# A change to a kernel

A Trainium2 kernel in Tile. Each change is traced through the code before it is run; then its result is given, and at the end why.

## The inputs

From the reference program:

~~~python
kernel_name = 'mk_decoder_preln_d1_seqx_r4_683c66'
~~~

The reference program's inputs, by name, type and shape:

~~~text
x: float32 [32, 128, 256]
ctx_1024: float32 [32, 128, 256]
L0_attn_Wq: float32 [256, 256]
L0_attn_bq: float32 [256]
L0_attn_Wk: float32 [256, 256]
L0_attn_bk: float32 [256]
L0_attn_Wv: float32 [256, 256]
L0_attn_bv: float32 [256]
L0_attn_Wo: float32 [256, 256]
L0_attn_bo: float32 [256]
L0_xattn_Wq: float32 [256, 256]
L0_xattn_Wk: float32 [256, 256]
L0_xattn_Wv: float32 [256, 256]
L0_ffn_w1_w: float32 [1024, 256]
L0_ffn_w1_s: float32 [1024]
L0_ffn_w2_w: float32 [1024, 256]
L0_ffn_w2_s: float32 [1024]
L0_ffn_h1_w: float32 [1024, 1024]
L0_ffn_h1_s: float32 [1024]
L0_ffn_h2_w: float32 [1024, 1024]
L0_ffn_h2_s: float32 [1024]
L0_ffn_w3_w: float32 [256, 1024]
L0_ffn_w3_s: float32 [256]
~~~

## The kernel

This version passes the check below. Lines that stand in the diff are not repeated here, as marked.

~~~python
from contextlib import ExitStack
import concourse.bass as bass
import concourse.tile as tile
from concourse import mybir
from concourse.bass import ts
# ... lines 6 to 11 stand in the diff
AX = mybir.AxisListType
PSUM = bass.MemoryType.PSUM
P = 128
B, S, D = 32, 128, 256
H, HD = 16, 16
HID = 1024
DC = D // P
HC = HID // P
# ... lines 20 to 29 stand in the diff
    + [(4, k, D) for k in range(HC)]
)
QK_SCALE = 0.25
@with_exitstack
def decoder_block_kernel(
    ctx: ExitStack,
    tc: tile.TileContext,
    x: bass.AP,
    ctxT: bass.AP,
    wattn: bass.AP,
    w1T: bass.AP,
    w2T: bass.AP,
    h1T: bass.AP,
    h2T: bass.AP,
    w3T: bass.AP,
    cols: bass.AP,
    rows: bass.AP,
    out: bass.AP,
):
    nc = tc.nc
    const = ctx.enter_context(tc.tile_pool(name="const", bufs=1))
    xpool = ctx.enter_context(tc.tile_pool(name="xpool", bufs=1))
    small = ctx.enter_context(tc.tile_pool(name="small", bufs=4))
    ident = const.tile([P, P], F32, name="ident")
# ... lines 54 to 125 stand in the diff
        nc.sync.dma_start(
            out=stage[:, :width], in_=(w1T, w2T, h1T, h2T, w3T)[which][ts(k, P), :]
        )
        high = dst[:, k, :]
        nc.gpsimd.tensor_copy(high, stage[:, :width])
        nc.vector.scalar_tensor_tensor(
# ... lines 132 to 177 stand in the diff
                rden.unsqueeze(2).to_broadcast([P, H, HD]),
# ... lines 179 to 314 stand in the diff
            high = hid.tile([P, TB], F32R, tag="high", name=f"{name}h", bufs=16)
            low = hid.tile([P, TB], F32R, tag="low", name=f"{name}l", bufs=16)
# ... lines 317 to 322 stand in the diff
                for part in range(2):
                    nc.tensor.matmul(
                        pp,
                        lhsT=w[:, k, ts(c, P)],
                        rhs=parts[part],
                        start=(k == 0 and part == 0),
                        stop=(k == len(src) - 1 and part == 1),
                    )
            return pp
        def gelu_layer(w, src, c_scale):
            res = []
            for c in range(HC):
                t = hid.tile([P, TB], F32, tag="h", name="hg", bufs=3)
                nc.scalar.activation(
                    t, hidden(w, src, c), AF.Gelu, scale=col[:, c_scale + c : c_scale + c + 1]
                )
# ... lines 339 to 346 stand in the diff
                nc.scalar.activation(
                    sil, hidden(W1, xs3, c), AF.Silu, scale=col[:, C_W1 + c : C_W1 + c + 1]
                )
                t = hid.tile([P, TB], F32, tag="h", name="hs", bufs=3)
                nc.vector.scalar_tensor_tensor(
                    t, hidden(W2, xs3, c), col[:, C_W2 + c : C_W2 + c + 1], sil, ALU.mult, ALU.mult
                )
                h.append(split(t, "s"))
            h = gelu_layer(H1, h, C_H1)
            h = gelu_layer(H2, h, C_H2)
            for j in range(NB):
                b = blk * NB + j
                py = ps_f.tile([P, TB], F32, tag="mm", name="py")
                for k in range(HC):
                    for part in range(2):
                        nc.tensor.matmul(
                            py[:, :D],
                            lhsT=h[k][part][:, ts(j, S)],
                            rhs=W3[:, k, :],
                            start=(k == 0 and part == 0),
                            stop=(k == HC - 1 and part == 1),
                        )
                y = hid.tile([P, D], F32, tag="y", name="y", bufs=2)
                nc.vector.tensor_tensor(y, py[:, :D], row[:, 2, :], ALU.mult)
                nc.gpsimd.tensor_tensor(y, y, batch(b), ALU.add)
                nc.sync.dma_start(out=out[b], in_=y)
        count = small.tile([P, 1], F32, tag="count", name="count", bufs=1)
        nc.vector.tensor_reduce(count, flags, AX.X, ALU.add)
        ones = small.tile([P, 1], F32, tag="ones", name="ones", bufs=1)
        nc.gpsimd.memset(ones, 1.0)
        pc = ps_f.tile([P, TB], F32, tag="mm", name="pc")
        nc.tensor.matmul(pc[0:1, 0:1], lhsT=count, rhs=ones, start=True, stop=True)
        inexact = const.tile([1, 1], mybir.dt.int32, name="inexact")
        nc.vector.tensor_scalar(inexact, pc[0:1, 0:1], 0.0, None, ALU.is_gt)
    n_inexact = nc.values_load(
        inexact[0:1, 0:1], min_val=0, max_val=1, skip_runtime_bounds_check_because="it is 0 or 1"
    )
    with tc.If(n_inexact > 0):
        with tc.tile_pool(name="wg", bufs=1) as wg, tc.tile_pool(name="hig", bufs=2) as hig, tc.tile_pool(
            name="ps_g", bufs=8, space=PSUM
        ) as ps_g:
            full = []
            for w in (w1T, w2T, h1T, h2T, w3T):
                t = wg.tile([P, w.shape[0] // P, w.shape[1]], F32, name=f"G{len(full)}")
                nc.sync.dma_start(out=t, in_=w.rearrange("(c p) o -> p c o", p=P))
                full.append(t)
            def product(w, src, c):
                pp = ps_g.tile([P, TB], F32, tag="mm", name="pg")
                for k, t in enumerate(src):
                    nc.tensor.matmul(
                        pp[:, :S], lhsT=w[:, k, ts(c, P)], rhs=t, start=(k == 0), stop=(k == len(src) - 1)
                    )
                return pp[:, :S]
            def layer(make):
                res = []
                for c in range(HC):
                    t = hig.tile([P, S], F32, tag="gh", name="gh", bufs=20)
                    make(t, c)
                    res.append(t)
                return res
# ... lines 407 to 413 stand in the diff
                    pt = ps_g.tile([P, TB], F32, tag="mm", name="gpt")
                    nc.tensor.transpose(pt[:, :S], xn[:, ts(c, P)], ident)
                    t = hig.tile([P, S], F32, tag="xT", name="gxT", bufs=4)
                    nc.scalar.copy(t, pt[:, :S])
                    h.append(t)
                def gated(t, c):
                    sil = hig.tile([P, S], F32, tag="gs", name="gs")
                    nc.scalar.activation(
                        sil, product(full[0], h, c), AF.Silu, scale=col[:, C_W1 + c : C_W1 + c + 1]
                    )
                    nc.vector.scalar_tensor_tensor(
                        t, product(full[1], h, c), col[:, C_W2 + c : C_W2 + c + 1], sil, ALU.mult, ALU.mult
                    )
                h = layer(gated)
                for w, c_scale in ((full[2], C_H1), (full[3], C_H2)):
                    h = layer(
                        lambda t, c: nc.scalar.activation(
                            t, product(w, h, c), AF.Gelu, scale=col[:, c_scale + c : c_scale + c + 1]
                        )
                    )
                py = ps_g.tile([P, TB], F32, tag="mm", name="pgy")
                for k in range(HC):
                    nc.tensor.matmul(
                        py[:, :D], lhsT=h[k], rhs=full[4][:, k, :], start=(k == 0), stop=(k == HC - 1)
                    )
                y = hig.tile([P, D], F32, tag="gy", name="gy")
                nc.vector.tensor_tensor(y, py[:, :D], row[:, 2, :], ALU.mult)
                nc.gpsimd.tensor_tensor(y, y, batch(b), ALU.add)
                nc.sync.dma_start(out=out[b], in_=y)
def kernel(**inputs):
    import numpy as np
    import concourse.bacc as bacc
    from concourse.bass_utils import run_bass_kernel_spmd as run
    a = {k: np.asarray(v) for k, v in inputs.items()}
    def columns(v):
        return v.reshape(-1, P).T
# ... lines 450 to 461 stand in the diff
                )
            ]
        ),
        "w1T": a["L0_ffn_w1_w"].T,
        "w2T": a["L0_ffn_w2_w"].T,
        "h1T": a["L0_ffn_h1_w"].T,
        "h2T": a["L0_ffn_h2_w"].T,
        "w3T": a["L0_ffn_w3_w"].T,
# ... lines 470 to 476 stand in the diff
                )
            ],
            axis=1,
        ),
        "rows": np.stack([a["L0_attn_bv"], a["L0_attn_bo"], a["L0_ffn_w3_s"]]),
    }
    nc = bacc.Bacc("TRN2", target_bir_lowering=False, num_devices=1)
    ins, args = {}, []
    for name, v in arrays.items():
        v = np.ascontiguousarray(v)
        ins[f"in_{name}_dram"] = v
        args.append(
            nc.dram_tensor(f"in_{name}_dram", v.shape, mybir.dt.from_np(v.dtype), kind="ExternalInput").ap()
        )
    args.append(nc.dram_tensor("out_0_dram", (B, S, D), F32, kind="ExternalOutput").ap())
    with tile.TileContext(nc) as tc:
        decoder_block_kernel(tc, *args)
    r = run(nc, [ins], core_ids=[0])
    return r.results[0]["out_0_dram"]
~~~

## The check

Each version is built for the chip and then run in the instruction-level simulator with its race detector on. The run must end, and the outputs must be finite and agree with the reference within bounds. A version can fail by a data race, a semaphore race, a deadlock, NaN or inf, wrong values, a read of memory that it has not written, or a refusal by the build. The simulator fills memory that was never written with NaN and refuses most reads of bytes that still belong to an earlier tile. Tile gives a tile its slot at its first write; tiles of one tag take their slots in the order in which the code first writes them, while other ready work may be reordered; a deadlock over slots is found when the kernel is built. The race detector takes semaphore waits and drains, with what follows from them, as order. Queue order serves between TensorE's matmuls and transposes, except in the row-tile case below; on another engine it does not order a compute instruction's write after an earlier compute instruction's read, whatever the distance. It also counts as data races, when nothing orders them, two engines on one PSUM bank and 32-partition quadrant, reads included; two matmuls from different row tiles of one tiling mode into one bank and quadrant; and two Pool instructions in which different Q7 cores both read or both write the same 16 partitions, the cores being counted from each operand's start partition. A wait on an engine's compute instruction covers its earlier compute instructions. Most reads of SBUF or PSUM bytes last written under another tensor's name are refused, padding included.

## Change 1, to the kernel above

~~~diff
--- before.py
+++ after.py
@@ -6,6 +6,7 @@
 from concourse.masks import make_identity, make_upper_triangular
 from concourse._compat import with_exitstack
 F32 = mybir.dt.float32
+I32 = mybir.dt.int32
 F32R = mybir.dt.float32r
 AF = mybir.ActivationFunctionType
 ALU = mybir.AluOpType
@@ -20,10 +21,13 @@
 NB = 4
 TB = NB * S
 NBLK = B // NB
+NPAIR = B // 2
+SKEW = 3
 G = 4
-VW = HD + 1
+VW = 2 * HD
 LN_EPS = 1e-5
 ATTN_EPS = 1e-6
+RSQRT_SEED = 1597463007.0
 FFN_SLICES = (
     [(m, k, HID) for m in (0, 1) for k in range(DC)]
     + [(m, k, HID) for m in (2, 3) for k in range(HC)]
@@ -54,72 +58,20 @@
     make_identity(nc, ident)
     causal = const.tile([P, P], F32, name="causal")
     make_upper_triangular(nc, causal, val=1.0, diag=True)
-    eps = const.tile([P, 1], F32, name="eps")
-    nc.gpsimd.memset(eps, LN_EPS)
     col = const.tile([P, cols.shape[1]], F32, name="col")
     nc.scalar.dma_start(out=col, in_=cols)
     C_PAR, C_PARS, C_BQ, C_BK, C_W1, C_W2, C_H1, C_H2 = 0, 2, 4, 6, 8, 16, 24, 32
     row = const.tile([P, 3, D], F32, name="row")
     nc.scalar.dma_start(out=row, in_=rows.partition_broadcast(P))
-    xs = [xpool.tile([P, NB, D], F32, tag=f"x{n}", name=f"x{n}") for n in range(NBLK)]
+    xs = [xpool.tile([P, 2, D], F32, tag=f"x{n}", name=f"x{n}") for n in range(NPAIR)]
     def batch(b):
-        return xs[b // NB][:, b % NB, :]
-    def stats(mv, b):
-        st = small.tile([P, 6], F32, tag="st", name="st")
-        nc.vector.bn_stats(out=st, in_=batch(b))
-        nc.vector.bn_aggr(out=mv[:, b, :], in_=st)
-    def inverse_deviation(mv, rstd, b0, b1):
-        nc.scalar.activation(rstd[:, b0:b1], mv[:, b0:b1, 1], AF.Sqrt, bias=eps)
-        nc.vector.reciprocal(rstd[:, b0:b1], rstd[:, b0:b1])
-    def normed(ln, mv, rstd, blk):
-        xns = []
-        for j in range(NB):
-            b = blk * NB + j
-            xn = ln.tile([P, D], F32, tag="xn", name="xn", bufs=4)
-            nc.vector.tensor_scalar(
-                xn, batch(b), mv[:, b, 0:1], rstd[:, b : b + 1], ALU.subtract, ALU.mult
-            )
-            xns.append(xn)
-        return xns
-    def transposed(ps, xns, c):
-        pt = ps.tile([P, TB], F32, tag="mm", name="pt")
-        for j in range(NB):
-            nc.tensor.transpose(pt[:, ts(j, S)], xns[j][:, ts(c, P)], ident)
-        return pt
-    def normed_transposed(ps, ln, mv, rstd, blk):
-        xnT = ln.tile([P, DC, TB], F32, tag="xnT", name="xnT")
-        xns = normed(ln, mv, rstd, blk)
-        for c in range(DC):
-            nc.scalar.copy(xnT[:, c, :], transposed(ps, xns, c))
-        return xnT
-    def project(ps, w, src, c):
-        pp = ps.tile([P, TB], F32, tag="mm", name="pp")
-        for d in range(DC):
-            nc.tensor.matmul(
-                pp, lhsT=w[:, d, ts(c, P)], rhs=src[:, d, :], start=(d == 0), stop=(d == DC - 1)
-            )
-        return pp
-    def token_major(ps, w, src, j):
-        pp = ps.tile([P, TB], F32, tag="mm", name="pv")
-        for d in range(DC):
-            nc.tensor.matmul(
-                pp[:, :D], lhsT=src[:, d, ts(j, S)], rhs=w[:, d, :], start=(d == 0), stop=(d == DC - 1)
-            )
-        return pp[:, :D]
-    def slot(h):
-        c, g, e = h // 8, (h % 8) // 2, h % 2
-        return g, 2 * c + e
-    mv1 = const.tile([P, B, 2], F32, name="mv1")
-    rstd1 = const.tile([P, B], F32, name="rstd1")
-    mv2 = const.tile([P, B, 2], F32, name="mv2")
-    rstd2 = const.tile([P, B], F32, name="rstd2")
-    mv3 = const.tile([P, B, 2], F32, name="mv3")
-    rstd3 = const.tile([P, B], F32, name="rstd3")
-    W1, W2, H1 = (
-        const.tile([P, w.shape[0] // P, w.shape[1]], F32R, name=n)
-        for n, w in (("W1", w1T), ("W2", w2T), ("H1", h1T))
+        return xs[b // 2][:, b % 2, :]
+    W1, W2 = (
+        const.tile([P, w.shape[0] // P, w.shape[1]], F32R, name=n) for n, w in (("W1", w1T), ("W2", w2T))
     )
     flags = const.tile([P, len(FFN_SLICES)], F32, name="flags")
+    nmean3 = const.tile([P, B], F32, name="nmean3")
+    rstd3 = const.tile([P, B], F32, name="rstd3")
     def load_exact(stages, n, dst):
         which, k, width = FFN_SLICES[n]
         stage = stages.tile([P, HID], F32, tag="stage", name="stage")
@@ -132,46 +84,138 @@
             stage[:, :width], stage[:, :width], 1.0, high.bitcast(F32), ALU.mult, ALU.not_equal,
             accum_out=flags[:, n : n + 1],
         )
-    with tc.tile_pool(name="wa", bufs=1) as wa, tc.tile_pool(name="ln", bufs=2) as ln, tc.tile_pool(
-        name="stages", bufs=2
-    ) as stages, tc.tile_pool(
-        name="qk", bufs=2
-    ) as qkp, tc.tile_pool(name="att", bufs=2) as att, tc.tile_pool(
-        name="ps_mm", bufs=4, space=PSUM
-    ) as ps_mm, tc.tile_pool(name="ps_sc", bufs=1, space=PSUM) as ps_sc:
+    def pair_stats(n, nmean, rstd):
+        mv = small.tile([P, 2, 2], F32, tag="mv", name="mv")
+        for j in range(2):
+            st = small.tile([P, 6], F32, tag="st", name="st")
+            nc.vector.bn_stats(out=st, in_=xs[n][:, j, :])
+            nc.vector.bn_aggr(out=mv[:, j, :], in_=st)
+        nc.gpsimd.tensor_scalar(nmean, mv[:, :, 0], -1.0, None, ALU.mult)
+        v = small.tile([P, 2], F32, tag="v", name="v")
+        nc.vector.tensor_scalar(v, mv[:, :, 1], LN_EPS, None, ALU.add)
+        nc.vector.tensor_scalar(rstd.bitcast(I32), v.bitcast(I32), -0.5, RSQRT_SEED, ALU.mult, ALU.add)
+        hv = small.tile([P, 2], F32, tag="hv", name="hv")
+        nc.gpsimd.tensor_scalar(hv, v, -0.5, None, ALU.mult)
+        t = small.tile([P, 2], F32, tag="t", name="t")
+        for _ in range(4):
+            nc.gpsimd.tensor_tensor(t, rstd, rstd, ALU.mult)
+            nc.gpsimd.tensor_tensor(t, t, hv, ALU.mult)
+            nc.gpsimd.tensor_scalar(t, t, 1.5, None, ALU.add)
+            nc.gpsimd.tensor_tensor(rstd, rstd, t, ALU.mult)
+    with ExitStack() as pools, tc.manual_schedule(engines={mybir.EngineType.PE}):
+        pool = lambda name, bufs, **kw: pools.enter_context(tc.tile_pool(name=name, bufs=bufs, **kw))
+        wa, att, stages = pool("wa", 1), pool("att", 2), pool("stages", 2)
+        ps_s = pool("ps_s", 1, space=PSUM)
+        ps_m = pool("ps_m", 4, space=PSUM)
         W = wa.tile([P, 7, DC, D], F32, name="W")
-        nc.sync.dma_start(out=xs[0], in_=x[0:NB].rearrange("b s d -> s b d"))
-        for n in range(7):
-            nc.sync.dma_start(out=W[:, n], in_=wattn[n].rearrange("(c p) o -> p c o", p=P))
-            if n + 1 < NBLK:
-                nc.sync.dma_start(
-                    out=xs[n + 1], in_=x[(n + 1) * NB : (n + 2) * NB].rearrange("b s d -> s b d")
-                )
+        order = (1, 0, 2, 3, 5, 4, 6)
+        loads = iter(range(NPAIR))
+        def load_x(count):
+            for n, _ in zip(loads, range(count)):
+                nc.sync.dma_start(out=xs[n], in_=x[2 * n : 2 * n + 2].rearrange("b s d -> s b d"))
+        load_x(1)
+        for n in order:
+            nc.scalar.dma_start(out=W[:, n], in_=wattn[n].rearrange("(c p) o -> p c o", p=P))
+            load_x(2)
+        load_x(NPAIR)
         WQ, WK, WV, WO, XQ, XK, XV = (W[:, n] for n in range(7))
-        def values_tile():
-            v = att.tile([P, H, VW], F32, tag="v", name="v", bufs=3)
-            nc.gpsimd.memset(v[:, :, HD:VW], 1.0)
-            return v
-        def weighted_values(weights, v):
-            po = ps_mm.tile([P, TB], F32, tag="mm", name="po")
-            for h in range(H):
-                g, k = slot(h)
+        va, vb = [], []
+        for n in range(2):
+            for vs, name in ((va, "va"), (vb, "vb")):
+                v = wa.tile([P, 2, H, VW], F32, name=f"{name}{n}")
+                nc.gpsimd.memset(v, 1.0)
+                vs.append(v)
+        zs = []
+        for n in range(2):
+            z = wa.tile([P, G, 32], F32, name=f"z{n}")
+            nc.gpsimd.memset(z, 0.0)
+            zs.append(z)
+        sel = wa.tile([P, 4], F32, name="sel")
+        nc.vector.tensor_reduce(
+            sel, ident.rearrange("p (g u i) -> p i g u", g=G, i=4)[:, :, :, 0:2], AX.XY, ALU.add
+        )
+        ones = wa.tile([P, P], F32R, name="ones")
+        nc.vector.tensor_scalar(ones, ident, 0.0, 1.0, ALU.mult, ALU.add)
+        def bank(name):
+            return ps_m.tile([P, 4, S], F32, tag="m", name=name)
+        def scores_banks(name):
+            return [ps_s.tile([P, 2, 4, S], F32, tag=f"s{u}", name=f"{name}{u}") for u in range(2)]
+        def normed_pair(n, nmean, rstd, tag):
+            xns = []
+            for j in range(2):
+                xn = att.tile([P, D], F32, tag=tag, name=tag, bufs=4)
+                nc.gpsimd.tensor_scalar(
+                    xn, xs[n][:, j, :], nmean[:, j : j + 1], rstd[:, j : j + 1], ALU.add, ALU.mult
+                )
+                xns.append(xn)
+            return xns
+        def transposed_pair(xns, tag):
+            pt = bank("pt").rearrange("p a s -> p (a s)").rearrange("p (c j s) -> p c j s", c=DC, j=2)
+            for j in range(2):
+                for c in range(DC):
+                    nc.tensor.transpose(pt[:, c, j, :], xns[j][:, ts(c, P)], ident)
+            xT = att.tile([P, DC, 2 * S], F32, tag=tag, name=tag)
+            nc.scalar.copy(xT.rearrange("p c t -> p (c t)"), pt.rearrange("p c j s -> p (c j s)"))
+            return xT
+        def project(w, src):
+            pp = bank("pp").rearrange("p a s -> p (a s)").rearrange("p (c t) -> p c t", c=DC)
+            for c in range(DC):
+                for d in range(DC):
+                    nc.tensor.matmul(
+                        pp[:, c, :], lhsT=w[:, d, ts(c, P)], rhs=src[:, d, :], start=(d == 0), stop=(d == DC - 1)
+                    )
+            return pp
+        def token_major(pp, w, src):
+            for d in range(DC):
+                nc.tensor.matmul(pp, lhsT=src[:, d, :], rhs=w[:, d, :], start=(d == 0), stop=(d == DC - 1))
+            return pp
+        def values(w, src):
+            pp = bank("pv").rearrange("p a s -> p (a s)").rearrange("p (j o) -> p j o", j=2)
+            for j in range(2):
+                token_major(pp[:, j, :], w, src[:, :, ts(j, S)])
+            return pp.rearrange("p j (h e) -> p j h e", e=HD)
+        def masked(src, c0, tag):
+            two = att.tile([P, DC, 2, 2 * S], F32, tag=tag, name=tag)
+            for par in range(2):
+                nc.gpsimd.tensor_scalar(
+                    two[:, :, par, :], src, col[:, c0 + par : c0 + par + 1], None, ALU.mult
+                )
+            return two
+        def scores(sc, loaded, streamed, j, c, start, stop):
+            for g in range(G):
                 nc.tensor.matmul(
-                    po[:, h * VW : (h + 1) * VW],
-                    lhsT=weights[g][:, k, :],
-                    rhs=v[:, h, :],
-                    start=True,
-                    stop=True,
-                )
-            return po[:, : H * VW].rearrange("p (h w) -> p h w", w=VW)
-        def divided(po, add):
+                    sc[g // 2][:, g % 2, 2 * c : 2 * c + 2, :],
+                    lhsT=loaded[32 * g : 32 * g + 32, c, ts(j, S)],
+                    rhs=streamed[32 * g : 32 * g + 32, c, :, ts(j, S)],
+                    start=start,
+                    stop=stop,
+                )
+        def weighted(weights, v, tag):
+            pf = bank("pf")
+            for i in range(4):
+                for g in range(G):
+                    nc.tensor.matmul(
+                        pf[32 * g : 32 * g + 32, i, :],
+                        lhsT=v[:, 4 * i + g, :],
+                        rhs=weights[g // 2][:, g % 2, i, :],
+                        start=True,
+                        stop=True,
+                    )
+            f = att.tile([P, 4, S], F32, tag=tag, name=tag)
+            nc.scalar.copy(f, pf)
+            return f
+        def divided(f, add, tag):
+            po = bank("po")
+            for i in range(4):
+                nc.tensor.transpose(po[:, i, :], f[:, i, :], ident)
+            po = po.rearrange("p i (g w) -> p (i g) w", w=VW)
             rden = small.tile([P, H], F32, tag="rden", name="rden")
             if add:
                 nc.vector.tensor_scalar(rden, po[:, :, HD], add, None, ALU.add)
                 nc.vector.reciprocal(rden, rden)
             else:
                 nc.vector.reciprocal(rden, po[:, :, HD])
-            o = att.tile([P, D], F32, tag="o", name="o", bufs=3)
+            o = att.tile([P, D], F32, tag=tag, name=tag)
             nc.vector.tensor_tensor(
                 o.rearrange("p (h e) -> p h e", e=HD),
                 po[:, :, 0:HD],
@@ -179,136 +223,197 @@
                 ALU.mult,
             )
             return o
-        for b in range(NB):
-            stats(mv1, b)
-        inverse_deviation(mv1, rstd1, 0, NB)
-        for b in range(NB, B):
-            stats(mv1, b)
-        inverse_deviation(mv1, rstd1, NB, B)
-        def elu_plus_one(pp, bias):
-            e = att.tile([P, TB], F32, tag="e", name="e")
-            nc.scalar.activation(e, pp, AF.Exp, bias=bias)
-            r = att.tile([P, TB], F32, tag="r", name="r")
-            nc.scalar.activation(r, pp, AF.Relu, bias=bias)
-            return e, r
-        def finish_linear(b, weights, v):
-            o = divided(weighted_values(weights, v), ATTN_EPS)
-            pt = ps_mm.tile([P, TB], F32, tag="mm", name="pot")
+        def pair_scalars():
+            return (
+                small.tile([P, 2], F32, tag="nmean", name="nmean"),
+                small.tile([P, 2], F32, tag="rstd", name="rstd"),
+            )
+        A = [dict() for _ in range(NPAIR)]
+        def a_norm(m):
+            scal = pair_scalars()
+            pair_stats(m, *scal)
+            A[m]["xn"] = normed_pair(m, *scal, "xna")
+            for j in range(2):
+                nc.gpsimd.tensor_tensor(xs[m][:, j, :], xs[m][:, j, :], row[:, 1, :], ALU.add)
+        def a_transpose(m):
+            A[m]["xT"] = transposed_pair(A[m].pop("xn"), "xTa")
+        def phi(pp, c0, tag):
+            e = att.tile([P, DC, 2 * S], F32, tag="e", name="e")
+            r = att.tile([P, DC, 2 * S], F32, tag="r", name="r")
+            for c in range(DC):
+                nc.scalar.activation(e[:, c, :], pp[:, c, :], AF.Exp, bias=col[:, c0 + c : c0 + c + 1])
+            for c in range(DC):
+                nc.scalar.activation(r[:, c, :], pp[:, c, :], AF.Relu, bias=col[:, c0 + c : c0 + c + 1])
+            t = att.tile([P, DC, 2 * S], F32, tag=tag, name=tag)
+            nc.vector.scalar_tensor_tensor(t, e, 1.0, r, ALU.min, ALU.add)
+            return t
+        def a_keys(m):
+            A[m]["k"] = phi(project(WK, A[m]["xT"]), C_BK, "ka")
+        def a_queries(m):
+            A[m]["q"] = masked(phi(project(WQ, A[m]["xT"]), C_BQ, "qa"), C_PAR, "qa2")
+        def a_values(m):
+            A[m]["v"] = v = va[m % 2]
+            nc.vector.tensor_tensor(
+                v[:, :, :, 0:HD],
+                values(WV, A[m].pop("xT")),
+                row[:, 0, :].rearrange("p (h e) -> p h e", e=HD).unsqueeze(1).to_broadcast([P, 2, H, HD]),
+                ALU.add,
+            )
+        def a_scores(m, j):
+            sc = scores_banks("sa")
+            for c in range(DC):
+                scores(sc, A[m]["k"], A[m]["q"], j, c, True, True)
+            A[m]["w", j] = weights = []
+            for u in range(2):
+                at = att.tile([P, 2, 4, S], F32, tag=f"at{u}", name="at", bufs=1)
+                nc.vector.tensor_tensor(
+                    at.rearrange("p g i s -> p (g i) s"),
+                    sc[u].rearrange("p g i s -> p (g i) s"),
+                    causal.unsqueeze(1).to_broadcast([P, 8, S]),
+                    ALU.mult,
+                )
+                weights.append(at)
+        def a_weighted(m, j):
+            A[m]["f", j] = weighted(A[m].pop(("w", j)), A[m]["v"][:, j], "fa")
+        def a_divide(m, j):
+            A[m]["o", j] = divided(A[m].pop(("f", j)), ATTN_EPS, "oa")
+        def a_turn(m, j):
+            pt = bank("pot").rearrange("p a s -> p (a s)")[:, : DC * S]
+            o = A[m].pop(("o", j))
             for c in range(DC):
                 nc.tensor.transpose(pt[:, ts(c, P)], o[:, ts(c, P)], ident)
             oT = att.tile([P, DC, S], F32, tag="oT", name="oT")
-            nc.scalar.copy(oT.rearrange("p c s -> p (c s)"), pt[:, : DC * S])
-            nc.gpsimd.tensor_tensor(batch(b), batch(b), row[:, 1, :], ALU.add)
-            nc.vector.tensor_tensor(batch(b), token_major(ps_mm, WO, oT, 0), batch(b), ALU.add)
-            stats(mv2, b)
-        pending = None
-        for blk in range(NBLK):
-            xnT = normed_transposed(ps_mm, ln, mv1, rstd1, blk)
-            kT = qkp.tile([P, DC, TB], F32, tag="a", name="kT")
-            q2 = qkp.tile([P, DC, 2, TB], F32, tag="a2", name="q2")
+            nc.scalar.copy(oT.rearrange("p c s -> p (c s)"), pt)
+            A[m]["oT", j] = oT
+        def a_out(m, j):
+            pp = token_major(bank("pw").rearrange("p a s -> p (a s)")[:, :D], WO, A[m].pop(("oT", j)))
+            nc.vector.tensor_tensor(xs[m][:, j, :], pp, xs[m][:, j, :], ALU.add)
+            if j == 1:
+                scal = pair_scalars()
+                pair_stats(m, *scal)
+                Bs[m]["xn"] = normed_pair(m, *scal, "xnb")
+        Bs = [dict() for _ in range(NPAIR)]
+        def b_load(m):
+            cT = att.tile([P, DC, 2 * S], F32, tag="cT", name="cT")
+            nc.sync.dma_start(out=cT, in_=ctxT[:, ts(m, 2 * S)].rearrange("(c p) t -> p c t", p=P))
+            Bs[m]["c"] = cT
+        def b_transpose(m):
+            Bs[m]["xT"] = transposed_pair(Bs[m].pop("xn"), "xTb")
+        def b_queries(m):
+            pp = project(XQ, Bs[m].pop("xT"))
+            Bs[m]["q"] = q = att.tile([P, DC, 2 * S], F32, tag="qb", name="qb")
+            nc.scalar.copy(q, pp)
+            Bs[m]["q2"] = masked(q, C_PARS, "qb2")
+        def b_keys(m):
+            pp = project(XK, Bs[m]["c"])
+            Bs[m]["k"] = k = att.tile([P, DC, 2 * S], F32, tag="kb", name="kb")
+            nc.scalar.copy(k, pp)
+            Bs[m]["k2"] = masked(k, C_PARS, "kb2")
+        def b_values(m):
+            Bs[m]["v"] = v = vb[m % 2]
+            nc.scalar.copy(v[:, :, :, 0:HD], values(XV, Bs[m].pop("c")))
+        def b_maxima(m, j):
+            sc = scores_banks("sm")
             for c in range(DC):
-                e, r = elu_plus_one(project(ps_mm, WK, xnT, c), col[:, C_BK + c : C_BK + c + 1])
-                nc.vector.scalar_tensor_tensor(kT[:, c, :], e, 1.0, r, ALU.min, ALU.add)
-                e, r = elu_plus_one(project(ps_mm, WQ, xnT, c), col[:, C_BQ + c : C_BQ + c + 1])
-                nc.vector.scalar_tensor_tensor(r, e, 1.0, r, ALU.min, ALU.add)
-                for par in range(2):
-                    nc.vector.tensor_scalar(
-                        q2[:, c, par, :], r, col[:, C_PAR + par : C_PAR + par + 1], None, ALU.mult
-                    )
-            for j in range(NB):
-                b = blk * NB + j
-                v = values_tile()
-                nc.vector.tensor_tensor(
-                    v[:, :, 0:HD],
-                    token_major(ps_mm, WV, xnT, j).rearrange("p (h e) -> p h e", e=HD),
-                    row[:, 0, :].rearrange("p (h e) -> p h e", e=HD),
-                    ALU.add,
-                )
-                weights = []
-                for g in range(G):
-                    sc = ps_sc.tile([P, 4, S], F32, tag=f"sc{g}", name=f"sc{g}")
-                    for c in range(DC):
-                        nc.tensor.matmul(
-                            sc[:, 2 * c : 2 * c + 2, :],
-                            lhsT=kT[32 * g : 32 * g + 32, c, ts(j, S)],
-                            rhs=q2[32 * g : 32 * g + 32, c, :, ts(j, S)],
-                            start=True,
-                            stop=True,
-                        )
-                    at = att.tile([P, 4, S], F32, tag="at", name="at", bufs=8)
-                    nc.vector.tensor_tensor(
-                        at, sc, causal.unsqueeze(1).to_broadcast([P, 4, S]), ALU.mult
-                    )
-                    weights.append(at)
-                if pending is not None:
-                    finish_linear(*pending)
-                pending = (b, weights, v)
-        finish_linear(*pending)
-        inverse_deviation(mv2, rstd2, 0, B)
-        for n, (which, _, _) in enumerate(FFN_SLICES):
-            if which <= 2:
-                load_exact(stages, n, (W1, W2, H1)[which])
-        def finish_softmax(b, weights, v):
-            o = divided(weighted_values(weights, v), None)
-            nc.gpsimd.tensor_tensor(batch(b), batch(b), o, ALU.add)
-            stats(mv3, b)
-        pending = None
-        for blk in range(NBLK):
-            cT = att.tile([P, DC, TB], F32, tag="cT", name="cT")
-            nc.sync.dma_start(out=cT, in_=ctxT[:, ts(blk, TB)].rearrange("(c p) t -> p c t", p=P))
-            k2 = qkp.tile([P, DC, 2, TB], F32, tag="a2", name="k2")
+                scores(sc, Bs[m]["q"], Bs[m]["k2"], j, c, True, True)
+            z = zs[j]
+            nm = small.tile([P, G, 4], F32, tag="nm", name="nm")
+            for u in range(2):
+                nc.vector.tensor_reduce(
+                    nm[:, 2 * u : 2 * u + 2, :], sc[u], AX.X, ALU.max, negate=True
+                )
+            high = z[:, :, 0:4].bitcast(F32R)
+            nc.vector.tensor_copy(high, nm)
+            nc.vector.tensor_tensor(z[:, :, 4:8], nm, z[:, :, 0:4], ALU.subtract)
+        def b_turn_maxima(m, j):
+            pz = bank("pz").rearrange("p a s -> p (a s)")[:, :S]
+            nc.tensor.transpose(pz, zs[j].rearrange("p g r -> p (g r)"), ident)
+            mT = att.tile([P, 4, S], F32R, tag="mT", name="mT")
+            nc.vector.tensor_tensor(
+                mT, pz.unsqueeze(1).to_broadcast([P, 4, S]), sel.unsqueeze(2).to_broadcast([P, 4, S]), ALU.mult
+            )
+            Bs[m]["mT", j] = mT
+        def b_scores(m, j):
+            sc = scores_banks("se")
             for c in range(DC):
-                pk = project(ps_mm, XK, cT, c)
-                for par in range(2):
-                    nc.scalar.activation(
-                        k2[:, c, par, :], pk, AF.Copy, scale=col[:, C_PARS + par : C_PARS + par + 1]
-                    )
-            xnT = normed_transposed(ps_mm, ln, mv2, rstd2, blk)
-            qT = qkp.tile([P, DC, TB], F32, tag="a", name="qT")
-            for c in range(DC):
-                nc.scalar.copy(qT[:, c, :], project(ps_mm, XQ, xnT, c))
-            for j in range(NB):
-                b = blk * NB + j
-                v = values_tile()
-                nc.vector.tensor_copy(
-                    v[:, :, 0:HD], token_major(ps_mm, XV, cT, j).rearrange("p (h e) -> p h e", e=HD)
-                )
-                weights = []
-                for g in range(G):
-                    sc = ps_sc.tile([P, 4, S], F32, tag=f"sc{g}", name=f"sx{g}")
-                    for c in range(DC):
-                        nc.tensor.matmul(
-                            sc[:, 2 * c : 2 * c + 2, :],
-                            lhsT=qT[32 * g : 32 * g + 32, c, ts(j, S)],
-                            rhs=k2[32 * g : 32 * g + 32, c, :, ts(j, S)],
-                            start=True,
-                            stop=True,
-                        )
-                    mx = small.tile([P, 4], F32, tag="mx", name="mx")
-                    nc.vector.tensor_reduce(mx, sc, AX.X, ALU.max)
-                    pr = att.tile([P, 4, S], F32, tag="pr", name="pr", bufs=4)
-                    nc.vector.tensor_tensor(
-                        pr, sc, mx.unsqueeze(2).to_broadcast([P, 4, S]), ALU.subtract
-                    )
-                    nc.scalar.activation(pr, pr, AF.Exp)
-                    pt = ps_mm.tile([P, 4, S], F32, tag="mm", name="ppt")
-                    for k in range(4):
-                        nc.tensor.transpose(pt[:, k, :], pr[:, k, :], ident)
-                    at = att.tile([P, 4, S], F32, tag="at", name="prT", bufs=8)
-                    nc.scalar.copy(at, pt)
-                    weights.append(at)
-                if pending is not None:
-                    finish_softmax(*pending)
-                pending = (b, weights, v)
-        finish_softmax(*pending)
-        inverse_deviation(mv3, rstd3, 0, B)
+                scores(sc, Bs[m]["k"], Bs[m]["q2"], j, c, c == 0, False)
+            mT = Bs[m].pop(("mT", j))
+            for g in range(G):
+                nc.tensor.matmul(
+                    sc[g // 2][:, g % 2],
+                    lhsT=ones[32 * g : 32 * g + 32, :],
+                    rhs=mT[32 * g : 32 * g + 32],
+                    start=False,
+                    stop=True,
+                )
+            Bs[m]["w", j] = weights = []
+            for u in range(2):
+                pr = att.tile([P, 2, 4, S], F32, tag=f"pr{u}", name="pr", bufs=1)
+                nc.scalar.activation(pr, sc[u], AF.Exp)
+                weights.append(pr)
+        def b_weighted(m, j):
+            Bs[m]["f", j] = weighted(Bs[m].pop(("w", j)), Bs[m]["v"][:, j], "fb")
+        def b_divide(m, j):
+            o = divided(Bs[m].pop(("f", j)), None, "ob")
+            nc.gpsimd.tensor_tensor(xs[m][:, j, :], xs[m][:, j, :], o, ALU.add)
+            if j == 1:
+                pair_stats(m, nmean3[:, 2 * m : 2 * m + 2], rstd3[:, 2 * m : 2 * m + 2])
+        def step(m):
+            b = m - SKEW
+            def a(f, m, *args):
+                if 0 <= m < NPAIR:
+                    f(m, *args)
+            a(a_norm, m + 2)
+            a(b_load, b + 2)
+            a(b_maxima, b, 0)
+            a(b_weighted, b - 1, 1)
+            a(a_divide, m - 1, 1)
+            a(b_transpose, b + 1)
+            a(b_keys, b + 1)
+            a(a_scores, m, 0)
+            a(b_turn_maxima, b, 0)
+            a(b_divide, b - 1, 1)
+            a(a_turn, m - 1, 1)
+            a(a_transpose, m + 1)
+            a(b_queries, b + 1)
+            a(b_scores, b, 0)
+            a(a_weighted, m, 0)
+            a(a_out, m - 1, 1)
+            a(a_keys, m + 1)
+            a(b_maxima, b, 1)
+            a(b_weighted, b, 0)
+            a(a_divide, m, 0)
+            a(a_queries, m + 1)
+            a(a_scores, m, 1)
+            a(b_turn_maxima, b, 1)
+            a(b_divide, b, 0)
+            a(a_turn, m, 0)
+            a(b_values, b + 1)
+            a(b_scores, b, 1)
+            a(a_weighted, m, 1)
+            a(a_out, m, 0)
+            a(a_values, m + 1)
+        a_norm(0)
+        a_norm(1)
+        b_load(0)
+        a_transpose(0)
+        a_keys(0)
+        a_queries(0)
+        a_values(0)
+        for m in range(NPAIR + SKEW + 1):
+            step(m)
+            if m == SKEW:
+                for n, (which, _, _) in enumerate(FFN_SLICES):
+                    if which <= 1:
+                        load_exact(stages, n, (W1, W2)[which])
     with tc.tile_pool(name="wf", bufs=1) as wf, ExitStack() as ctx2:
+        H1 = wf.tile([P, HC, HID], F32R, name="H1")
         H2 = wf.tile([P, HC, HID], F32R, name="H2")
         W3 = wf.tile([P, HC, D], F32R, name="W3")
         with tc.tile_pool(name="stages2", bufs=4) as stages:
             for n, (which, _, _) in enumerate(FFN_SLICES):
-                if which > 2:
-                    load_exact(stages, n, (H2, W3)[which - 3])
+                if which > 1:
+                    load_exact(stages, n, (H1, H2, W3)[which - 2])
         hid = ctx2.enter_context(tc.tile_pool(name="hid", bufs=2, reuse_waits="tile"))
         ps_f = ctx2.enter_context(tc.tile_pool(name="ps_f", bufs=8, space=PSUM))
         def split(t, name, engine=nc.gpsimd):
@@ -317,6 +422,11 @@
             (engine.copy if engine is nc.scalar else engine.tensor_copy)(high, t)
             nc.vector.tensor_tensor(low, t, high.bitcast(F32), ALU.subtract)
             return high, low
+        def transposed(xns, c):
+            pt = ps_f.tile([P, TB], F32, tag="mm", name="pt")
+            for j in range(NB):
+                nc.tensor.transpose(pt[:, ts(j, S)], xns[j][:, ts(c, P)], ident)
+            return pt
         def hidden(w, src, c):
             pp = ps_f.tile([P, TB], F32, tag="mm", name="ph")
             for k, parts in enumerate(src):
@@ -339,8 +449,15 @@
                 res.append(split(t, "g"))
             return res
         for blk in range(NBLK):
-            xns = normed(hid, mv3, rstd3, blk)
-            xs3 = [split(transposed(ps_f, xns, c), "x", nc.scalar) for c in range(DC)]
+            xns = []
+            for j in range(NB):
+                b = blk * NB + j
+                xn = hid.tile([P, D], F32, tag="xn", name="xn", bufs=4)
+                nc.vector.tensor_scalar(
+                    xn, batch(b), nmean3[:, b : b + 1], rstd3[:, b : b + 1], ALU.add, ALU.mult
+                )
+                xns.append(xn)
+            xs3 = [split(transposed(xns, c), "x", nc.scalar) for c in range(DC)]
             h = []
             for c in range(HC):
                 sil = hid.tile([P, TB], F32, tag="sil", name="sil", bufs=2)
@@ -407,7 +524,7 @@
             for b in range(B):
                 xn = hig.tile([P, D], F32, tag="xn", name="gxn")
                 nc.vector.tensor_scalar(
-                    xn, batch(b), mv3[:, b, 0:1], rstd3[:, b : b + 1], ALU.subtract, ALU.mult
+                    xn, batch(b), nmean3[:, b : b + 1], rstd3[:, b : b + 1], ALU.add, ALU.mult
                 )
                 h = []
                 for c in range(DC):
@@ -450,12 +567,13 @@
     odd = (np.arange(P) // HD) % 2
     parity = np.stack([1 - odd, odd], axis=1).astype(np.float32)
     scaled_parity = np.where(parity > 0, np.float32(QK_SCALE), np.float32(0))
+    by_group = np.arange(D).reshape(DC, 2, G, HD).transpose(0, 2, 1, 3).reshape(D)
     arrays = {
         "x": a["x"],
         "ctxT": a["ctx_1024"].reshape(B * S, D).T,
         "wattn": np.stack(
             [
-                a[n].T
+                (a[n][by_group] if n[-2:] in ("Wq", "Wk") else a[n]).T
                 for n in (
                     "L0_attn_Wq", "L0_attn_Wk", "L0_attn_Wv", "L0_attn_Wo",
                     "L0_xattn_Wq", "L0_xattn_Wk", "L0_xattn_Wv",
@@ -470,7 +588,7 @@
         "cols": np.concatenate(
             [parity, scaled_parity]
             + [
-                columns(a[n])
+                columns(a[n][by_group] if n[-2:] in ("bq", "bk") else a[n])
                 for n in (
                     "L0_attn_bq", "L0_attn_bk",
                     "L0_ffn_w1_s", "L0_ffn_w2_s", "L0_ffn_h1_s", "L0_ffn_h2_s",
~~~

### Trace

1. The diff, hunk by hunk.
 - Constants: `I32`, `NPAIR = 16`, `SKEW = 3`, `VW = 32`, and a seed for the inverse square root.
 - Const tiles: `eps`, `mv1..3`, `rstd1..2` and `H1` leave; `nmean3` and `rstd3` are per-pair outputs. `xs` becomes 16 tiles `[P, 2, D]`, tags `x0..x15`.
 - `pair_stats`: statistics, then four Newton steps on Pool.
 - Attention: `manual_schedule` on PE; pools `wa`, `att`, `stages`, `ps_s` (tags `s0`, `s1`) and `ps_m` (tag `m`, 4 slots). New `load_x`, value tiles `va`/`vb`, `zs`, `sel`, `ones`.
 - Softmax now subtracts the maximum by an accumulating matmul; `step` interleaves both attentions.
 - FFN: `H1` moves to `wf`; `xn` uses add of `nmean3`; `transposed` takes `ps_f`.
 - Host: `by_group` permutes the Wq, Wk, bq and bk rows.

2. PSUM space. `[P, 2, 4, S]` F32 is 4096 bytes, two banks, times tags `s0` and `s1`: four banks. `ps_m` is four of 2048 bytes. Eight in all, the exact number of banks. Closed.

3. Do different row tiles share a bank in `scores`? Row tile g writes `sc[g // 2][:, g % 2, ...]`: g=0 gives s0 bank 0, g=1 s0 bank 1, g=2 s1 bank 0, g=3 s1 bank 1. The `ones[32 * g : ...]` matmul keeps the same g-to-bank map, and both tags have a single slot, so later tiles do too. Distinct banks close it.

4. Does accumulation in `b_scores` lose a partial sum? For c=0, `start` is True and columns 0..255 are written; c=1 runs with `start` False on columns 256..511, whose bits were just cleared, so it overwrites. The `ones` matmul then finds all bits set and adds. The Trainium skill's PSUM page gives exactly this rule for a group whose first matmul alone clears the bank. Closed.

5. Head mapping. `by_group` places head 8c+4u+g at chunk c, group g, half u. Slot i = 2c+u, so the head is 4i+g, matching `v[:, 4 * i + g, :]` and `p (i g) w`. `sel[p, i]` is 1 for p%32 in {i, 4+i}, picking the high and low rows of `z`. The result is the negated maximum for (g, i). Consistent.

6. `weighted` writes `pf[32g:32g+32, i, :]` with K=128: column tiles, single matmuls. The 32 columns of `v` are all set by `memset(v, 1.0)`, the first 16 overwritten; column 16 is the denominator. Pool operands (`masked`, `normed_pair`, `pair_stats`) are all in SBUF and start at partition 0. `pz`, `sc` and `po` are each the sole PSUM input of their Vector instruction.

7. Slots under fixed PE order. `at{u}` has one slot: `a_scores(m,0)`, `a_weighted(m,0)`, `a_scores(m,1)`, `a_weighted(m,1)`, so one is live. `pr{u}` likewise: `b_weighted(b-1,1)` precedes `b_scores(b,0)`. `cT` with two slots: `b_load(0)` is issued twice, before the steps and at m=1 (b+2 = 0); the first copy is never read and its slot is released. `xna` with four slots holds pairs m+1 and m+2. Nothing waits on a later PE instruction.

8. SBUF. Attention: const 21056, xpool 32768, wa about 32288, att 104448, stages 8192, small about 1500 bytes: some 200 KB against about 212800. FFN: const and inexact 21056, xpool 32768, small 1472, wf 73728, hid 81920 = 210944 bytes. About 1,900 below the limit, but the former version sums to 32 bytes more, since `mv*`/`rstd*` shrink by 928 with `eps` and `small` grows by 896. It fits.

9. Who writes each `xs[n]` before its first read? The only loads are in `load_x`:
 `for n, _ in zip(loads, range(count)):`
 with `loads = iter(range(NPAIR))` shared between calls. `zip` takes from its first argument before its second. In `load_x(1)`: takes 0 from `loads` and 0 from the range, and loads `xs[0]`. It then takes 1 from `loads`, finds `range(1)` exhausted and ends. The 1 is consumed and no DMA is issued for it.

10. The remaining calls. The loop over `order` has seven trips of `load_x(2)`. Trip 1 loads 2 and 3 and drops 4. Trip 2 loads 5 and 6, drops 7. Trip 3 loads 8 and 9, drops 10. Trip 4 loads 11 and 12, drops 13. Trip 5 loads 14 and 15, then `loads` is exhausted. The last `load_x(NPAIR)` finds nothing. Pairs 1, 4, 7, 10 and 13 are never loaded.

11. Is there another writer of `xs[1]` before a read? `a_norm(1)` calls `pair_stats(1, ...)`, whose `nc.vector.bn_stats(out=st, in_=xs[n][:, j, :])` reads `xs[1]`. The first write to it is the later `tensor_tensor(xs[m][:, j, :], xs[m][:, j, :], row[:, 1, :], ALU.add)`, which itself reads it. `xs[1]` has its own tag `x1` and no earlier tile. The read is therefore of bytes no instruction wrote, on every schedule.

12. Weighing. PSUM, mapping, slots and space close. The dropped loads are certain and are met at the second pair, in the prologue. The forecast is a read of never-written memory at `bn_stats` on `xs[1]`; NaN in the outputs would only be its consequence.

Verdict before the run: it reads memory that it has not written, or goes out of bounds (chance of passing: 2 in 100).

### Result

The version read memory that it had not written, or went out of bounds.

~~~text
RuntimeError: Attempt to read data for sbuf tensor x1_79 (id: 11) accessed memory that's uninitialized
~~~

## Trying a fix

Steps 9 to 11 found this fault. `x1_79` in the message is the tile `xs[1]`, tag `x1`: `zip(loads, range(count))` takes pair 1 from `loads` in `load_x(1)` and drops it. The number 79 and id 11 are the tool's own labels. The repair must consume a pair only when the range grants one.

~~~diff
--- before.py
+++ after.py
@@ -112,5 +112,5 @@
         loads = iter(range(NPAIR))
         def load_x(count):
-            for n, _ in zip(loads, range(count)):
+            for _, n in zip(range(count), loads):
                 nc.sync.dma_start(out=xs[n], in_=x[2 * n : 2 * n + 2].rearrange("b s d -> s b d"))
         load_x(1)
~~~

With the range taken first, `load_x(1)` loads pair 0, the seven calls of `load_x(2)` load pairs 1 to 14, and `load_x(NPAIR)` loads pair 15: 16 loads, none dropped. No tile or byte is added. The early stop hid everything after the prologue: the fixed PE order over single-slot `s0` and `s1`, the mixed F32 and F32R accumulation, and the seeded inverse root. Those read sound, so a pass is likelier than not. Chance of passing: 85 in 100.

The patched version passed the check.

The pass confirms that all sixteen pairs reach their tiles in time and that the numbers agree with the reference; the patched version was not run on a chip. The patch cures the fault, adds no order and gives up nothing of the change. The forecast says the early stop hid "the fixed PE order over single-slot `s0` and `s1`"; a deadlock over slots is found when the kernel is built, and that build had already gone through.

## Why change 1 failed

The rule that decides the case comes from Python's `zip` in the printed code: it draws from its first argument before it asks the second, so a value drawn when the second is exhausted is lost. Before the change no iterator was shared: one load filled `xs[0]`, and the loop over seven weights loaded `xs[n + 1]` by its index, eight tiles in all. A chip would be harmed too (not run): those ten batches would be computed from whatever SBUF held.

The trace in hindsight. The forecast before the run was right, by the right cause. Step 9 decided it by the order in which `zip` draws; the list of lost pairs in step 10 recounts correctly; step 11 showed that no other line fills the tile before its first read.

The recount gives the same 210944 bytes in the FFN phase, about 1,900 below the limit of about 212,800, the same 104448 for `att`, and eight PSUM banks.

The message confirms steps 9 and 11 for `xs[1]` alone; the other four pairs of step 10 follow from the code. The patched version's pass also supports, in the build and the simulator, the closings on banks, accumulation, slots and space. The fault rested on no left-out line.

To carry over. When a change splits loads over several calls that share one iterator, list by hand which index each call takes and which it drops, checking the argument order of `zip`, and match the list against every tile that is read.
